# A change to a kernel

A Trainium2 kernel in raw Bass. Each change is traced through the code before it is run; then its result is given, and at the end why.

## The inputs

From the reference program:

~~~python
kernel_name = 'mk_metaformer_d4_conv_nchw96_r4_1760fa'
~~~

The reference program's inputs, by name, type and shape:

~~~text
x: float32 [16, 24, 56, 56]
L0_conv_w_qkv: float32 [24, 288]
L0_conv_pos_emb: float32 [169, 3]
L0_conv_w_out: float32 [96, 24]
L0_conv_b_out: float32 [24]
L0_ffn_W1: float32 [96, 24]
L0_ffn_b1: float32 [96]
L0_ffn_W2: float32 [24, 96]
L0_ffn_b2: float32 [24]
L1_conv_in_proj_w: float32 [96, 24]
L1_conv_conv2d_w: float32 [48, 1, 3, 3]
L1_conv_m_in_proj_w: float32 [96, 48]
L1_conv_m_conv1d_w: float32 [48, 1, 3]
L1_conv_m_conv1d_b: float32 [48]
L1_conv_m_x_proj_w: float32 [35, 48]
L1_conv_m_dt_proj_w: float32 [48, 3]
L1_conv_m_dt_proj_b: float32 [48]
L1_conv_m_A_log: float32 [48, 16]
L1_conv_m_D: float32 [48]
L1_conv_m_out_proj_w: float32 [48, 48]
L1_conv_out_proj_w: float32 [24, 48]
L1_ffn_W1: float32 [96, 24]
L1_ffn_b1: float32 [96]
L1_ffn_W2: float32 [24, 96]
L1_ffn_b2: float32 [24]
L2_conv_xw: float32 [64, 24]
L2_conv_xb: float32 [64]
L2_conv_bcw: float32 [128, 24]
L2_conv_bcb: float32 [128]
L2_conv_dw: float32 [64, 24]
L2_conv_db: float32 [64]
L2_conv_yw: float32 [64, 64]
L2_conv_yb: float32 [64]
L2_conv_mw: float32 [64, 256]
L2_conv_mb: float32 [64]
L2_conv_gw: float32 [64, 256]
L2_conv_gb: float32 [64]
L2_conv_ow: float32 [24, 64]
L2_conv_ob: float32 [24]
L2_ffn_W1: float32 [96, 24]
L2_ffn_b1: float32 [96]
L2_ffn_W2: float32 [24, 96]
L2_ffn_b2: float32 [24]
L3_conv_W_is: float32 [96, 24, 1, 3]
L3_conv_b_is: float32 [96]
L3_conv_W_ss: float32 [96, 24, 3]
L3_conv_b_ss: float32 [96]
L3_ffn_W1: float32 [96, 24]
L3_ffn_b1: float32 [96]
L3_ffn_W2: float32 [24, 96]
L3_ffn_b2: float32 [24]
~~~

## The kernel

This version passes the check below. Parts that the changes do not touch are left out, as marked.

~~~python
from contextlib import ExitStack
import numpy as np
import concourse.bass as bass
from concourse import mybir
F32 = mybir.dt.float32
BF16 = mybir.dt.bfloat16
F16 = mybir.dt.float16
E5M2 = mybir.dt.float8e5
U8 = mybir.dt.uint8
ALU = mybir.AluOpType
ACT = mybir.ActivationFunctionType
AX = mybir.AxisListType
# ... lines 13 to 20 left out
N = ROWS * SIDE
K = PIXELS // N
# ... lines 23 to 27 left out
BANK = 512
# ... lines 29 to 804 left out
def mamba_phase(nc, w, x, normed, mixed):
    with ExitStack() as ctx:
# ... lines 807 to 905 left out
        def done(i):
            return min(max(i, 0), ITEMS)
# ... lines 908 to 929 left out
        with nc.Block() as block:
# ... lines 931 to 1086 left out
            def _(pe):
# ... lines 1088 to 1123 left out
                def out_inner(r, m):
                    pe.wait_ge(yg_in[r % 2], 48 * (r // 2 + 1))
                    pe.wait_ge(silu_z, done(m + 1))
# ... lines 1127 to 1129 left out
                def out_outer(r, m):
                    pe.wait_ge(gated, r + 1)
                    reached(pe, bc_copied, done(m))
# ... lines 1133 to 1147 left out
                for j in range(FIRST, LAST):
                    front, inner, r = item(j + LEAD), item(j + LEAD - 1), by_one(j - LAG)
                    for k in range(6):
                        t = 6 * j + k - 1
                        if k == 3 and inner is not None:
                            reached(pe, taken, done(j - LAG))
# ... lines 1154 to 1161 left out
                        if k == 1 and front is not None:
                            reached(pe, silu_a, front)
                            reached(pe, silu_z, done(front - 1))
                            reached(pe, yi_copied, done(j - LAG))
                            project(front, 0)
                        if k == 2 and front is not None:
                            reached(pe, silu_b, front)
                            reached(pe, relued, done(front - 1))
# ... lines 1170 to 1515 left out
def four_scan_phase(nc, w, x, normed, mixed):
    with ExitStack() as ctx:
# ... lines 1518 to 1528 left out
        rest = buf.sbuf("rest", [P, N])
# ... lines 1530 to 1545 left out
        ps_in = [buf.psum(f"ps_in{i}", [P, BANK]) for i in range(4)]
# ... lines 1547 to 1551 left out
        (projected, sided, multiplied, fronted, turned, scanned, weighed, merged, sigmoided, gated,
         outed, resulted) = (buf.sem(n) for n in (
             "projected", "sided", "multiplied", "fronted", "turned", "scanned", "weighed", "merged",
             "sigmoided", "gated", "outed", "resulted"))
        U, DELTA, B_, C_ = range(4)
        counters = ((projected, 4), (sided, 4), (multiplied, 1), (fronted, 1), (turned, 1),
                    (scanned, DIRS), (weighed, DIRS), (merged, 1), (gated, 1), (outed, 1))
        def done(c, per_chunk=1):
            return (c + 3) * per_chunk
# ... lines 1561 to 1591 left out
        with nc.Block() as block:
            @block.sync
            def _(sp):
# ... lines 1595 to 1606 left out
                def load(f, k):
                    p = k % 2
                    sp.wait_ge(projected, done(f * K + k - 2, 4))
# ... lines 1610 to 1629 left out
            @block.tensor
            def _(pe):
                pe.wait_ge(weights_in, 11 * 16)
                for half in range(2):
                    rows = slice(64 * half, 64 * half + LAT)
                    pe.matmul(ps_in[0][rows, :], yw[:], merge_t.rearrange(
                        "m a d o -> m (a d o)"), start=True, stop=True)
                    for a in range(2):
                        for d in range(DIRS):
                            mm = pe.matmul(ps_in[1 + a][rows, 0:1], merge_t[:, a, d, :], yb[:],
                                           start=(d == 0), stop=(d == DIRS - 1))
                mm.then_inc(folded, 1)
                pe.wait_ge(prepared, 2)
                def tail(c, p):
                    pe.wait_ge(gated, done(c))
                    pe.wait_ge(resulted, c)
                    pe.matmul(ps_out[0:LAT, 0:N], w_out[:], prod[:], start=True, stop=True
                              ).then_inc(outed, 1)
                def slot(f, b, half, k, p, has_tail):
                    if f is not None:
                        c = f * K + k
                        pe.wait_ge(loaded[p], f * (K * 16) + (k // 2 * 32 + 32))
                        for i, read, count in (
                                (DELTA, sided, done(c - 1, 4) - 1), (U, multiplied, done(c - 1)),
                                (C_, sided, done(c - 1, 4)), (B_, fronted, done(c - 1))):
                            pe.wait_ge(read, count)
                            pe.matmul(ps_in[i][:, 0:N], w_in[:, i, :], xin[p][:, :, 1:SIDE + 1],
                                      start=True, stop=True).then_inc(projected, 1)
                    if b is None:
                        return
                    c = b * K + k
                    if has_tail:
                        tail(c - 1, 1 - p)
                    pe.wait_ge(gated, done(c - 1))
                    for n in range(DIRS):
                        pe.wait_ge(weighed, done(c - 1, DIRS) + (n + 1))
                        for rows, ps in zip((IMAGE_0, IMAGE_1), ps_merged):
                            mm = pe.matmul(ps[:, 0:N], w_merge[rows, n, :], products(n, p)[rows, :],
                                           start=(n == 0), stop=(n == DIRS - 1))
                    mm.then_inc(merged, 1)
                stages(pe, slot, tail)
            @block.scalar
            def _(act):
                act.wait_ge(weights_in, 11 * 16)
                act.wait_ge(prepared, 2)
                def open_gate(c, p):
                    act.wait_ge(merged, done(c))
                    act.wait_ge(gated, done(c - 1))
                    act.activation(gate[IMAGE_0], ps_merged[0][IMAGE_1, 0:N], ACT.Sigmoid,
                                   bias=merge_b[IMAGE_1, 1:2]).then_inc(opened, 1)
                    act.activation(gate[IMAGE_1], ps_merged[1][IMAGE_0, 0:N], ACT.Sigmoid,
                                   bias=merge_b[IMAGE_0, 1:2])
                    act.wait_ge(opened, c + 1)
                    act.activation(ps_merged[0][IMAGE_1, 0:N], ps_merged[1][IMAGE_1, 0:N],
                                   ACT.Identity, bias=merge_b[IMAGE_1, 0:1]
                                   ).then_inc(sigmoided, 1)
                def store(c, p):
                    act.wait_ge(outed, done(c))
                    reached(act, left, c * 32)
                    act.activation(result[:], ps_out[0:LAT, 0:N], ACT.Identity,
                                   bias=b_out[:, 0:1]).then_inc(resulted, 1)
                def tail(c, p):
                    open_gate(c, p)
                    store(c, p)
                def turn(c, half, k):
                    act.wait_ge(fronted, done(c))
                    act.activation(turned_rows("drive", half, k),
                                   ring(drive, half)[:, k * N:(k + 1) * N].rearrange(
                                       "p (y x) -> p y x", x=SIDE), ACT.Copy).then_inc(turned, 1)
                def slot(f, b, half, k, p, has_tail):
                    if f is not None and k > 0:
                        turn(f * K + k - 1, half, k - 1)
                    elif b is not None and k == 0:
                        turn(b * K + (K - 1), 1 - half, K - 1)
                    if has_tail:
                        open_gate(b * K + k - 1, 1 - p)
                    if f is not None:
                        c = f * K + k
                        at = slice(k * N, (k + 1) * N)
                        if not isinstance(f, int) or f > 1:
# ... lines 1710 to 1722 stand in the diff
                    if has_tail:
                        store(b * K + k - 1, 1 - p)
                stages(act, slot, tail)
            @block.vector
            def _(dve):
                dve.memset(xin[0][:], 0.0)
                dve.memset(xin[1][:], 0.0)
                for i, (sem, per_chunk) in enumerate(counters):
                    dve.memset(small[:, i:i + 1], 0.0).then_inc(sem, 2 * per_chunk)
                dve.memset(product_b[:], 0.0)
                dve.memset(zero[:], 0.0).then_inc(prepared, 1)
                dve.wait_ge(weights_in, 11 * 16)
                dve.wait_ge(folded, 1)
                dve.wait_ge(prepared, 1)
                for rows, other in ((IMAGE_0, IMAGE_1), (IMAGE_1, IMAGE_0)):
                    both = ps_in[0][rows, :].rearrange("i (a d o) -> i a d o", a=2, d=DIRS)
                    dve.tensor_copy(w_merge[rows, :, rows], both[:, 0])
                    dve.tensor_copy(w_merge[rows, :, other], both[:, 1])
                dve.tensor_tensor(merge_b[:, 0:1], merge_b[:, 0:1], ps_in[1][:, 0:1], ALU.add)
                dve.tensor_tensor(merge_b[:, 1:2], merge_b[:, 1:2], ps_in[2][:, 0:1], ALU.add
                                  ).then_inc(prepared, 1)
                dve.wait_ge(prepared, 2)
                dve.tensor_copy(product_b[IMAGE_0], merge_b[IMAGE_0, 0:1]).then_inc(prepared, 1)
                dve.wait_ge(prepared, 3)
                def tail(c, p):
                    dve.wait_ge(sigmoided, c + 1)
                    dve.wait_ge(outed, done(c - 1))
                    dve.scalar_tensor_tensor(prod[:], ps_merged[0][:, 0:N], product_b[:, 0:1],
                                             gate[:], ALU.add, ALU.mult).then_inc(gated, 1)
                def scan(c, half, k, p, n):
                    d = ORDER[n]
                    a, v = scan_order("decay", half, d, k), scan_order("drive", half, d, k)
                    out, before = h[p][:, n, :], zero[:]
                    if d not in FORWARD:
                        a, v, out = a[:, ::-1], v[:, ::-1], out[:, ::-1]
                    if k > 0:
                        last = N - 1 if d in FORWARD else 0
                        before = h[1 - p][:, n, last:last + 1]
                    dve.tensor_tensor_scan(out, a, v, before, ALU.mult, ALU.add
# ... lines 1762 to 1768 stand in the diff
                def drive_with(f, half, k, p):
                    c = f * K + k
                    dve.wait_ge(multiplied, done(c))
                    dve.wait_ge(projected, done(c, 4))
                    dve.tensor_tensor(ring(drive, half)[:, k * N:(k + 1) * N],
                                      ps_in[B_][:, 0:N], ub[:], ALU.mult
                                      ).then_inc(fronted, 1)
                def slot(f, b, half, k, p, has_tail):
# ... lines 1777 to 1782 stand in the diff
                            if n == 2:
                                dve.wait_ge(turned, done(b * K + (K - 1)))
                            scan(c, 1 - half, k, p, n)
                    if has_tail:
                        tail(b * K + k - 1, 1 - p)
                    if f is not None:
                        share(f, k, p)
                    if b is not None:
                        scan(c, 1 - half, k, p, 3)
                    if f is not None:
                        drive_with(f, half, k, p)
                stages(dve, slot, tail)
            @block.gpsimd
            def _(pool):
                def slot(f, b, half, k, p, has_tail):
                    if b is None:
                        return
                    c = b * K + k
                    pool.wait_ge(merged, done(c - 2))
                    pool.wait_ge(sided, done(b * K + (K - 1), 4))
                    for n, d in enumerate(ORDER):
                        pool.wait_ge(scanned, done(c - 1, DIRS) + (n + 1))
                        if n == 1:
                            pool.wait_ge(merged, done(c - 1))
                        hd, out = h[p][:, n, :], products(n, p)[:, :]
                        if d not in FORWARD:
                            out = out[:, ::-1]
                        if d not in BY_ROW:
                            hd = hd.rearrange("p (x y) -> p x y", y=SIDE)
                            out = out.rearrange("p (x y) -> p x y", y=SIDE)
                        pool.tensor_tensor(out, hd, in_order(cs, 1 - half, d, k), ALU.mult
                                           ).then_inc(weighed, 1)
                stages(pool, slot, lambda c, p: None)
GATES = 4
PAIRED = GATES // 2
HALF_LANES = P // 2
LOADED = ((0, 10), (10, 30), (30, PAD))
def row_lstm_phase(nc, w, x, normed, mixed):
    with ExitStack() as ctx:
        buf = Buffers(nc, ctx, "lstm")
        w_x = buf.sbuf("w_x", [P, 2, PAIRED, P])
        w_h = buf.sbuf("w_h", [P, 3, PAIRED, P])
        biases = buf.sbuf("biases", [P, 2, 2])
        bias = buf.sbuf("bias", [P, 2])
        w_bias = buf.sbuf("w_bias", [P, P])
        ones = buf.sbuf("ones", [P, J * SIDE])
        xs = buf.sbuf("xs", [P, J, PAD, PAD])
        hs = buf.sbuf("hs", [P, J, SIDE + 1, PAD])
        cell = buf.sbuf("cell", [P, J, SIDE])
        new = [buf.sbuf(f"new{p}", [P, J, SIDE]) for p in range(2)]
        opened = [buf.sbuf(f"opened{p}", [P, 2, J, SIDE]) for p in range(2)]
        output = [buf.sbuf(f"output{p}", [P, J, SIDE]) for p in range(2)]
        kept = [buf.sbuf(f"kept{p}", [P, J, SIDE]) for p in range(2)]
        added = [buf.sbuf(f"added{p}", [P, J, SIDE]) for p in range(2)]
        squashed = [buf.sbuf(f"squashed{p}", [P, J, SIDE]) for p in range(2)]
        ps = [buf.psum(f"ps{p}", [P, PAIRED, 2, BANK]) for p in range(2)]
        x_weights_in, h_weights_in, biases_in, prepared, zeroed, stored, stored_last = (
            buf.sem(n) for n in ("x_weights_in", "h_weights_in", "biases_in", "prepared",
                                 "zeroed", "stored",
                                 "stored_last"))
        rows_in = [buf.sem(f"rows_in{part}") for part in range(len(LOADED))]
        summed, opens, tanhed, outputs, kepts, addeds, cells, squasheds, hidden = (
            buf.sem(n) for n in ("summed", "opens", "tanhed", "outputs", "kepts", "addeds",
                                 "cells", "squasheds", "hidden"))
        W = J * SIDE
        FORGET_INPUT, NEW_OUTPUT = 0, 1
        NEW, OUTPUT = 0, 1
        LANES = (slice(0, HALF_LANES), slice(HALF_LANES, P))
        def each_row(eng, row):
            row(0, 0)
            row(1, 1)
            with eng.Fori(1, SIDE // 2) as t:
                row(t * 2, 0)
                row(t * 2 + 1, 1)
        def load_rows(eng, part):
            first, end = LOADED[part]
            at = slice(first * PAD, end * PAD)
            for g in range(G):
                whole = J - (g == G - 1)
                eng.dma_start(
# ... lines 1863 to 1874 left out
        def store_row(eng, g, k, r, done):
            eng.dma_start(by_group[g, k][:, :, r * SIDE:(r + 1) * SIDE],
                          group_rows(hs, g)[:, :, bass.ds(k * ROWS + (r + 1), 1), 1:SIDE + 1
                                            ].rearrange("c j o q -> c j (o q)")
                          ).then_inc(done, 16)
        with nc.Block() as block:
# ... lines 1881 to 1937 left out
            def _(act):
# ... lines 1939 to 1941 left out
                def row(y, p):
                    act.wait_ge(summed, y * PAIRED + 1)
                    reached(act, cells, y)
                    act.activation(opened[p][:].rearrange("c h j q -> c h (j q)"),
                                   ps[p][:, FORGET_INPUT, :, 0:W], ACT.Sigmoid
# ... lines 1947 to 1953 left out
                    for half, lanes in enumerate(LANES):
                        other = LANES[1 - half]
                        op = act.activation(output[p][lanes].rearrange("c j q -> c (j q)"),
                                            ps[p][other, NEW_OUTPUT, half, 0:W], ACT.Sigmoid,
# ... lines 1958 to 2020 left out
    w.update(ff_w1=ff_w1, ff_w2=ff_w2, ff_b1=ff_b1, ff_b2=ff_b2)
# ... lines 2022 to 2143 left out
~~~

## The check

Each version is built for the chip and then run in the instruction-level simulator with its race detector on. The run must end, and the outputs must be finite and agree with the reference within bounds. A version can fail by a data race, a semaphore race, a deadlock, NaN or inf, wrong values, a read of memory that it has not written, or a refusal by the build. The simulator fills memory that was never written with NaN and refuses most reads of bytes that still belong to an earlier tile.

## Change 1, to the kernel above

~~~diff
--- before.py
+++ after.py
@@ -1710,13 +1710,13 @@
                             act.wait_ge(weighed, done((f - 1) * K - 1, DIRS))
                         act.wait_ge(multiplied, done(c - 1))
                         act.wait_ge(projected, done(c - 1, 4) + 1)
+                        act.activation(rest[:], ps_in[DELTA][:, 0:N], ACT.Sigmoid
+                                       ).then_inc(sided, 1)
                         act.activation(ring(decay, half)[:, at], ps_in[DELTA][:, 0:N],
                                        ACT.Sigmoid, scale=-1.0).then_inc(sided, 1)
                         act.activation(turned_rows("decay", half, k),
                                        ps_in[DELTA][:, 0:N].rearrange("p (y x) -> p y x", x=SIDE),
                                        ACT.Sigmoid, scale=-1.0).then_inc(sided, 1)
-                        act.activation(rest[:], ps_in[DELTA][:, 0:N], ACT.Sigmoid
-                                       ).then_inc(sided, 1)
                         act.wait_ge(projected, done(c - 1, 4) + 3)
                         act.activation(ring(cs, half)[:, at], ps_in[C_][:, 0:N], ACT.Copy
                                        ).then_inc(sided, 1)
@@ -1762,7 +1762,7 @@
                                            ).then_inc(scanned, 1)
                 def share(f, k, p):
                     c = f * K + k
-                    dve.wait_ge(sided, done(c - 1, 4) + 3)
+                    dve.wait_ge(sided, done(c - 1, 4) + 1)
                     dve.wait_ge(projected, done(c - 1, 4) + 2)
                     dve.tensor_tensor(ub[:], ps_in[U][:, 0:N], rest[:], ALU.mult
                                       ).then_inc(multiplied, 1)
@@ -1777,6 +1777,7 @@
                     if b is not None:
                         c = b * K + k
                         dve.wait_ge(fronted, done(b * K + (K - 1)))
+                        dve.wait_ge(sided, done(b * K + (K - 1), 4) - 1)
                         dve.wait_ge(scanned, done(c - 1, DIRS))
                         dve.wait_ge(weighed, done(c - 2, DIRS))
                         for n in range(3):
~~~

### Trace

1. Hunks in diff order.
 - ACT slot: the activation writing `rest` moves ahead of the two writing `ring(decay, half)` and `turned_rows("decay", half, k)`. All three read `ps_in[DELTA]` and each increments `sided` by 1.
 - DVE `share`: the wait on `sided` drops from `done(c - 1, 4) + 3` to `+ 1`.
 - DVE slot: a new wait `sided >= done(b*K + (K-1), 4) - 1` stands ahead of the scans.

2. Base counts. `counters` gives `sided` 2*4 = 8 at start, and `done(c, 4)` = 4c+12, so chunk 0 moves it from 8 to 12. The new order is 9 `rest`, 10 decay ring, 11 turned decay, 12 `cs`. For chunk 5, the base is 28, then 29 `rest`, 30, 31, and 32 `cs`. There are still four increments per chunk, so later chunks keep their bases.

3. Does `share` read a finished `rest`? At c=0 it waits for 9, which needs the initial 8 plus the `rest` increment. At c=5 it waits for 29, again the `rest` increment. The increments are attached to the activations, and the Trainium skill's PSUM page says that an engine-attached update fires on completion. All ACT increments come from one strict FIFO queue, so no later activation can supply the count in place of `rest`. The U operand still has `projected >= done(c-1,4)+2`, and PE issues DELTA, U, C_, B_ in that order.

4. Can ACT overwrite `rest` before the previous `share` has read it? Moving the write earlier leaves it below `act.wait_ge(multiplied, done(c - 1))`, and `multiplied` is incremented by the `share` of chunk c-1. That wait closes it.

5. Can PE overwrite `ps_in[DELTA]` too soon? For chunk c it waits `sided >= done(c-1,4) - 1`: at c=1 this is 11, at c=0 it is 7. Value 11 is the third DELTA read, whichever activation that is. C_ waits for the full `done(c-1,4)`, the `cs` increment. Both positions keep their meaning.

6. DVE may now read `ps_in[U]` while ACT still reads `ps_in[DELTA]`. The two are separate tensors `[P, BANK]` of 512 elements; as fp32 that is one 2 KiB bank each, so the overlap is across banks. A matmul into U for chunk c+1 waits for `multiplied >= done(c)`, which holds off PE.

7. The weakened wait used to order the decay writes ahead of the scans by way of the DVE queue. What orders them now? The scans of image b read both decay forms. For b=0 the new wait asks for 4(K-1)+12-1 = 4K+7: that is the turned decay of chunk K-1, and all earlier decay writes lie below it. For b=1 it is 8K+7. The wait stands ahead of n=0, 1, 2, and `scan(c, 1 - half, k, p, 3)` follows it on the same queue. In the last pass with f None it still runs, since it depends on b only.

8. Could this wait hang? ACT's decay activations for the last chunk of b sit in the previous pass. They need `multiplied` of the chunk before, the DELTA projection, the older `weighed`, and the ACT work ahead of them. None needs the new scan that DVE is holding. DVE has also already waited for `fronted` of that chunk. No cycle appears.

9. Did `multiplied` or `fronted` carry decay ordering to anyone else? `multiplied` guards U, `rest` and `ub`. `fronted` guards B_, the drive turn and the scans, and the scans now have their own wait. The Pool engine waits for full `sided` and for `scanned`, so `cs` stays covered.

10. `ub` is rewritten by `share` of chunk c+1 after `drive_with` of chunk c reads it. ACT's `turn` waits `fronted >= done(c)` ahead of the next chunk's `rest`, for k>0 and through the `elif` at k=0. So `sided + 1` still follows that read.

11. Decay reuse two images later: ACT's `act.wait_ge(weighed, done((f - 1) * K - 1, DIRS))` precedes all three activations and covers every scan of image f-2. The reorder stays below it. For f = 0 and 1 no earlier image used that half.

12. Form of the new wait: the Pool block already passes `done(b * K + (K - 1), 4)` to a wait, and PE subtracts 1 from such a count, so the expression builds the same way. The definitions in lines 1561–1591 are left out; the change touches none of those names.

13. Weighing: no fault was found. The riskiest new access is DVE scanning the turned decay of the last chunk, and `dve.wait_ge(sided, done(b * K + (K - 1), 4) - 1)` closes it. The forecast is that the version passes.

Verdict before the run: it passes the check (chance of passing: 95 in 100).

### Result

The version passed the check. It also gave the right result on a Trainium2 chip.

## Why change 1 passed

A near version failed with a data race:

~~~text
RaceCondition: Single-core race (core 0)
READ(scan_decay) without proper synchronization with prior op WRITE(scan_decay) which is Activation instruction #2947, but this READ is only synchronized with Activation instructions through #2946.
Prior Instruction I-22785 : ACT Activation out=[dt.float32@scan_decay_set+2744:[[6272, 128], [1, 392]]] in=[dt.float32@scan_ps_in1_set:[[512, 128], [1, 392]], 0, -1, 0] func=ActivationFunctionType.Sigmoid  update:S[scan_sided]++1
[cut]
~~~

From that version to this one:

~~~diff
--- before.py
+++ after.py
@@ -1778,4 +1778,5 @@
                         c = b * K + k
                         dve.wait_ge(fronted, done(b * K + (K - 1)))
+                        dve.wait_ge(sided, done(b * K + (K - 1), 4) - 1)
                         dve.wait_ge(scanned, done(c - 1, DIRS))
                         dve.wait_ge(weighed, done(c - 2, DIRS))
~~~

The risk is the lowered wait in `share`. With `+ 3` it also ordered both decay writes before the later scans on the DVE queue; with `+ 1` it covers only `rest`. For b=0, chunk K-1 raises `sided` from 4K+4: `rest` gives 4K+5, the decay ring 4K+6, the turned decay 4K+7. `share` now stops at 4K+5. `fronted` adds no later ACT work, since DVE raises it itself after `share`. `dve.wait_ge(sided, done(b * K + (K - 1), 4) - 1)` asks for 4K+7 before the first scan.

The near version lacks exactly that line. Its message names ACT Sigmoid #2947 writing `scan_decay` from `scan_ps_in1`, with the read synchronized only through #2946. The contiguous 392-element output starting at 2744 = 7 × 392 points to a ring write, likely the last chunk; #2946 is then likely `rest`. The reader is not named; likely it is one of the scans before `dve.wait_ge(turned, done(b * K + (K - 1)))`, since that wait follows later ACT work.

The message shows that the read needs a wait that covers the write. That an engine-attached increment fires on completion comes from the PSUM page. The version passed the simulator and, separately, was right on the chip.

The trace in hindsight. The forecast was right. Step 7 decided it: it asked what replaced the ordering lost from `share` and recounted the new wait to 4K+7, the turned decay of the last chunk. Step 8 then argued that this wait does not hang, and the completed run agrees. The counts in the steps hold. Step 13, though, named the turned decay as the riskiest read. The message points to the ring write, and the wait on `turned`, which follows the turned decay write on the ACT queue, likely already covered the scans that read the turned form. Step 7's statement that the scans read both decay forms rests on `scan_order`, whose definition is not printed, and step 8 depends partly on `stages`, also left out. The near version's race confirms that a scan-side read of `scan_decay` needed the added wait; the trace could not see that run.

To carry over. When producers are reordered so that a consumer can wait for a lower semaphore count, check which later reads on that consumer's queue relied on the old higher count, and that a wait covering the writes that the lower count no longer covers stands before the first of them.
